# A change to a kernel

A Trainium2 kernel in Tile. Each change is traced through the code before it is run; then its result is given, and at the end why.

## The inputs

From the reference program:

~~~python
kernel_name = 'mk_perceiver_d1_seqx_r8_b6b185'
~~~

The reference program's inputs, by name, type and shape:

~~~text
x: float32 [16, 32, 512]
ctx_4096: float32 [16, 512, 512]
L0_xattn_W_lin1: float32 [64, 256]
L0_xattn_b_lin1: float32 [64]
L0_xattn_W_lin2: float32 [64, 256]
L0_xattn_b_lin2: float32 [64]
L0_xattn_W_conv1: float32 [32, 64]
L0_xattn_W_conv2: float32 [64, 64]
L0_xattn_W_conv3: float32 [32, 128]
L0_attn_norm_w: float32 [512]
L0_attn_in_proj_w: float32 [18560, 512]
L0_attn_conv_w: float32 [10240, 4]
L0_attn_conv_b: float32 [10240]
L0_attn_dt_bias: float32 [128]
L0_attn_A_log: float32 [128]
L0_attn_Dp: float32 [128]
L0_attn_gnorm_w: float32 [8192]
L0_attn_out_proj_w: float32 [512, 8192]
L0_ffn_w1q: float32 [1376, 128]
L0_ffn_a1: float32 [2, 512]
L0_ffn_b1: float32 [1376, 2]
L0_ffn_w3q: float32 [1376, 128]
L0_ffn_a3: float32 [2, 512]
L0_ffn_b3: float32 [1376, 2]
L0_ffn_w2q: float32 [512, 344]
L0_ffn_a2: float32 [2, 1376]
L0_ffn_b2: float32 [512, 2]
~~~

## The kernel

This version passes the check below. Parts that the changes do not touch are left out, as marked.

~~~python
from contextlib import ExitStack
import concourse.bass as bass
import concourse.tile as tile
from concourse import mybir
from concourse.masks import make_identity
from concourse._compat import with_exitstack
F32 = mybir.dt.float32
F16 = mybir.dt.float16
BF16 = mybir.dt.bfloat16
I32 = mybir.dt.int32
AF = mybir.ActivationFunctionType
ALU = mybir.AluOpType
AX = mybir.AxisListType
PSUM = bass.MemoryType.PSUM
DRAM = bass.MemoryType.DRAM
P = 128
B = 16
C = 32
D = 512
NBG = 4
M = 4
K = 10
NG = 12
NGRP = -(-D // NG)
NB = 3
QB = NB * K
NJ = NG // NB
NI = NJ * 4
CB = 3
NCH = -(-NGRP // CB)
CW = CB * NG * K
CN = CB * NG
BITS = 10
EPS = 1e-5
KR = 10
BIG = float(1 << 24)
SM = 1.0 / float(32.0 ** 0.5)
H_M, G_M, SEQ = 128, 8, 32
D_INNER = 8192
NT = D_INNER // P
TG = NT // G_M
HT = 86
NHT = 16
@with_exitstack
def kernel_body(ctx: ExitStack, tc: tile.TileContext, I, out):
    nc = tc.nc
    const = ctx.enter_context(tc.tile_pool(name="const", bufs=1))
    dram = ctx.enter_context(tc.tile_pool(name="dram", bufs=1, space=DRAM))
    id32 = const.tile([P, P], F32, name="id32")
    make_identity(nc, id32)
    ones = const.tile([P, P], F32, name="ones")
    nc.vector.memset(ones, 1.0)
    xt = const.tile([P, NBG, D], F32, name="xt")
    nc.sync.dma_start(out=xt, in_=I["x"].rearrange("(g p) n -> p g n", p=P))
    def rstd_steps(pool, dst, var, k, key):
        t = pool.tile([P, k], F32, tag="rs_t", name=f"rst_{key}")
        nc.vector.tensor_scalar(t, var, EPS, None, ALU.add)
        s = pool.tile([P, k], F32, tag="rs_s", name=f"rss_{key}")
        nc.scalar.activation(s, t, AF.Ln)
        r = pool.tile([P, k], F32, tag="rs_r", name=f"rsr_{key}")
        nc.scalar.activation(r, s, AF.Exp, scale=-0.5)
        yield
        h = pool.tile([P, k], F32, tag="rs_h", name=f"rsh_{key}")
        nc.vector.tensor_tensor(h, r, r, ALU.mult)
        nc.vector.tensor_tensor(h, h, t, ALU.mult)
        nc.vector.tensor_scalar(h, h, -0.5, 1.5, ALU.mult, ALU.add)
        nc.vector.tensor_tensor(dst, r, h, ALU.mult)
    def rstd(*args):
        for _ in rstd_steps(*args):
            pass
    def layernorm_steps(pool, dst, src, key):
        st = pool.tile([P, 6], F32, tag="ln_st", name=f"lnst_{key}")
        nc.vector.bn_stats(st, src)
        mv = pool.tile([P, 2], F32, tag="ln_mv", name=f"lnmv_{key}")
        nc.vector.bn_aggr(mv, st)
        r = pool.tile([P, 1], F32, tag="ln_r", name=f"lnr_{key}")
        yield from rstd_steps(pool, r, mv[:, 1:2], 1, key)
        nc.vector.tensor_scalar(dst, src, mv[:, 0:1], r, ALU.subtract, ALU.mult)
    def layernorm(*args):
        for _ in layernorm_steps(*args):
            pass
    nc.scalar.preload_act_table_set("natural_log_exp_and_others")
    with ExitStack() as cx:
        graph_part(nc, tc, cx, I, dram, id32, ones, xt, layernorm_steps, rstd_steps)
    with ExitStack() as cx:
        scan_part(nc, tc, cx, I, id32, ones, xt, layernorm, rstd)
    with ExitStack() as cx:
        ffn_part(nc, tc, cx, I, id32, xt, layernorm, out)
def node_orders(nc, tc, I, dram, id32):
    own = dram.tile([M * B, KR, D], BF16, name="own")
    others = dram.tile([M * B, KR, D], BF16, name="others")
    with ExitStack() as cx:
        pool = cx.enter_context(tc.tile_pool(name="keys", bufs=1))
        tmp = cx.enter_context(tc.tile_pool(name="keys_tmp", bufs=3))
        ps = cx.enter_context(tc.tile_pool(name="keys_ps", bufs=2, space=PSUM))
        for dst, v, rows in ((own, -1.0, (0, 4)), (others, 1.0, (2, 7))):
            t = pool.tile([M * B, 3, D], BF16, name=f"sign{rows[0]}")
            nc.gpsimd.memset(t, v)
            for r0, n in zip(rows, (2, 3)):
                nc.sync.dma_start(out=dst[:, r0:r0 + n], in_=t[:, :n])
        NX = 3 * B
        X = pool.tile([NX, D], F32, name="X")
        nc.sync.dma_start(out=X, in_=I["coords"])
        mn = pool.tile([NX, 1], F32, name="mn")
        nc.vector.tensor_reduce(mn, X, AX.X, ALU.min)
        mx = pool.tile([NX, 1], F32, name="mx")
        nc.vector.tensor_reduce(mx, X, AX.X, ALU.max)
        rng = pool.tile([NX, 1], F32, name="rng")
        nc.vector.tensor_tensor(rng, mx, mn, ALU.subtract)
        nc.vector.tensor_scalar(rng, rng, 1e-6, None, ALU.add)
        rc = pool.tile([NX, 1], F32, name="rc")
        nc.vector.reciprocal(rc, rng)
        q0 = pool.tile([NX, 1], F32, name="q0")
        nc.vector.tensor_scalar(q0, rc, float(2 ** BITS - 1), None, ALU.mult)
        nrng = pool.tile([NX, 1], F32, name="nrng")
        nc.vector.tensor_scalar(nrng, rng, -1.0, None, ALU.mult)
        top = pool.tile([NX, 1], F32, name="top")
        nc.vector.memset(top, float(2 ** BITS - 1))
        rem = pool.tile([NX, 1], F32, name="rem")
        nc.scalar.activation(rem, q0, AF.Identity, bias=top, scale=nrng)
        scale = pool.tile([NX, 1], F32, name="scale")
        nc.scalar.activation(scale, rem, AF.Identity, bias=q0, scale=rc)
        v = pool.tile([NX, D], F32, name="v")
        nc.vector.tensor_scalar(v, X, mn, scale, ALU.subtract, ALU.mult)
        vi = pool.tile([NX, D], I32, name="vi")
        nc.vector.tensor_copy(vi, v)
        vf = pool.tile([NX, D], F32, name="vf")
        nc.vector.tensor_copy(vf, vi)
        over = pool.tile([NX, D], F32, name="over")
        nc.vector.tensor_tensor(over, vf, v, ALU.is_gt)
        nc.vector.tensor_tensor(vf, vf, over, ALU.subtract)
        nc.vector.tensor_scalar(vf, vf, 0.0, float(2 ** BITS - 1), ALU.max, ALU.min)
        pt = ps.tile([P, 4, NX], F32, tag="pt", name="pt")
        for c in range(4):
            nc.tensor.transpose(pt[:, c, :], vf[:, c * P:(c + 1) * P], id32[:NX, :NX])
        Q = pool.tile([P, 3, 4, B], I32, name="Q")
        nc.vector.tensor_copy(Q.rearrange("p a c b -> p c a b"), pt.rearrange("p c (a b) -> p c a b", a=3))
        N = 4 * B
        XX = pool.tile([P, 3, M, N], I32, name="XX")
        H = [pool.tile([P, 2, N], I32, name=f"H{i}") for i in range(3)]
# ... lines 141 to 147 left out
        def new(key):
            made.append(tmp.tile([P, 2 * N], I32, tag=key, name=f"{key}_{len(made)}"))
            return made[-1]
        def every_bit(src, k):
            m = new("m")
            nc.vector.tensor_scalar(m, src, 31 - k, 31, ALU.logical_shift_left, ALU.arith_shift_right)
            return m
        for k in range(BITS - 1, 0, -1):
            low = (1 << k) - 1
# ... lines 157 to 172 left out
        t = pool.tile([P, 2 * N], I32, name="gray")
# ... lines 174 to 179 left out
        W = M * N
        xx = XX.rearrange("p i m n -> p (i m n)")
        for s, mask in ((16, 0x030000FF), (8, 0x0300F00F), (4, 0x030C30C3), (2, 0x09249249)):
            sp = tmp.tile([P, 3 * W], I32, tag="sp", name=f"sp{s}", bufs=2)
# ... lines 184 to 186 left out
        key = pool.tile([P, W], I32, name="key")
        nc.vector.scalar_tensor_tensor(key, parts[1], 1, parts[2], ALU.logical_shift_left, ALU.bitwise_or)
        nc.vector.scalar_tensor_tensor(key, parts[0], 2, key, ALU.logical_shift_left, ALU.bitwise_or)
        hi = pool.tile([P, W], I32, name="hi")
        nc.vector.tensor_scalar(hi, key, 15, None, ALU.logical_shift_right)
        idx = pool.tile([P, M, 4, B], I32, name="idx")
        nc.gpsimd.iota(idx, pattern=[[0, M], [P, 4], [0, B]], base=0, channel_multiplier=1)
        lo = pool.tile([P, W], I32, name="lo")
        nc.vector.tensor_scalar(lo, key, (1 << 15) - 1, 9, ALU.bitwise_and, ALU.logical_shift_left)
        nc.vector.tensor_tensor(lo, lo, idx.rearrange("p m c b -> p (m c b)"), ALU.bitwise_or)
        keys = []
        for nm, src, scale in (("KH", hi, float(1 << 26)), ("KL", lo, 1.0)):
            t = pool.tile([P, 4, M, B], F32, name=nm)
# ... lines 200 to 204 left out
        for nm, src, n, r0 in (("rh", keys[0], 2, 0), ("rl", keys[1], 3, 4)):
            pr = ps.tile([M * B, D], F32, tag="pr", name=f"p{nm}")
# ... lines 207 to 210 left out
            r = pool.tile([M * B, D], F32, name=nm)
            nc.scalar.copy(r, pr)
            for k in range(n):
                t = pool.tile([M * B, D], BF16, name=f"{nm}{k}")
# ... lines 215 to 220 left out
def graph_part(nc, tc, cx, I, dram, id32, ones, xt, layernorm_steps, rstd_steps):
    gc = cx.enter_context(tc.tile_pool(name="gconst", bufs=1))
    own, others = node_orders(nc, tc, I, dram, id32)
    idb = gc.tile([P, P], BF16, name="idb")
    make_identity(nc, idb)
    id30 = gc.tile([P, QB], F32, name="id30")
# ... lines 227 to 229 left out
    smc = gc.tile([P, 1], F32, name="smc")
    nc.vector.tensor_reduce(smc, id30, AX.X, ALU.add)
    nc.vector.tensor_scalar(smc, smc, SM, None, ALU.mult)
    it2 = gc.tile([P, D], F16, name="it2")
    nc.gpsimd.iota(it2, pattern=[[2, D]], base=-(D - 1), channel_multiplier=0, allow_small_or_imprecise_dtypes=True)
    NQ = NG * K
    mL = gc.tile([P, 4, 32], BF16, name="mL")
    mR = gc.tile([P, NI * QB], BF16, name="mR")
# ... lines 238 to 253 left out
    with tc.tile_pool(name="wprep", bufs=1) as wp, tc.tile_pool(name="wprep_ps", bufs=1, space=PSUM) as wps:
        for L, co in ((1, 32), (2, 64)):
            wa = wp.tile([64, P], F32, name=f"wa{L}")
            nc.sync.dma_start(out=wa, in_=I[f"wlA{L}"])
            wc = wp.tile([64, P], F32, name=f"wc{L}")
            nc.sync.dma_start(out=wc, in_=I[f"wlC{L}"])
            wt = wp.tile([64, co], F32, name=f"wt{L}")
            nc.sync.dma_start(out=wt, in_=I[f"wcT{L}"])
            bl = wp.tile([64, 1], F32, name=f"bl{L}")
            nc.sync.dma_start(out=bl, in_=I[f"bl{L}"])
            npair = co // 32
            pw = wps.tile([P, 4, co], F32, tag="pw", name=f"pw{L}")
            for b in range(4):
# ... lines 267 to 270 left out
            wf = wp.tile([P, 4, co], F32, name=f"wf{L}")
            nc.vector.tensor_copy(wf, pw)
            WA = []
            for k in range(3):
                wk3 = gc.tile([P, 4, 4, co], BF16, name=f"WA{L}_{k}")
                nc.vector.memset(wk3, 0.0)
                for b in range(4):
                    rb = slice(32 * b, 32 * b + 32)
                    nc.vector.tensor_copy(wk3[rb, :, b], wf[rb])
                    if k < 2:
                        nc.vector.tensor_tensor(wf[rb], wf[rb], wk3[rb, :, b], ALU.subtract)
                WA.append(wk3)
            pc = wps.tile([P, co], F32, tag="pc", name=f"pc{L}")
# ... lines 284 to 289 left out
            WC = gc.tile([P, npair, P], F32, name=f"WC{L}")
            nc.vector.memset(WC, 0.0)
            for b in range(4):
                pr, k = divmod(b * co, P)
                nc.vector.tensor_copy(WC[32 * b:32 * b + 32, pr, k:k + co], pc[32 * b:32 * b + 32, :])
            wt4 = wp.tile([64, P], F32, name=f"wtr{L}")
# ... lines 296 to 298 left out
            pb = wps.tile([P, 1], F32, tag="pb", name=f"pb{L}")
            nc.tensor.matmul(pb, lhsT=wt4, rhs=bl, start=True, stop=True)
            HB = gc.tile([P, 1], F32, name=f"HB{L}")
            nc.vector.tensor_copy(HB, pb)
            layers.append((L, co, npair, WA, WC, HB))
        W3 = gc.tile([P, 4, P], F32, name="W3")
        nc.vector.memset(W3, 0.0)
        for b in range(4):
            cols = slice(32 * b, 32 * b + 32)
            for j in range(2):
                nc.sync.dma_start(out=W3[cols, j, cols], in_=I["wc3T"][32 * j:32 * j + 32])
            nc.sync.dma_start(out=W3[64 * (b % 2):64 * (b % 2) + 64, 2 + b // 2, cols], in_=I["wc3T"][64:128])
    keep = cx.enter_context(tc.tile_pool(name="gkeep", bufs=1))
    big = cx.enter_context(tc.tile_pool(name="gbig", bufs=1))
    wk = cx.enter_context(tc.tile_pool(name="gwk", bufs=2))
    sm = cx.enter_context(tc.tile_pool(name="gsm", bufs=3))
    ps_s = cx.enter_context(tc.tile_pool(name="gps_s", bufs=2, space=PSUM))
    ps_2 = cx.enter_context(tc.tile_pool(name="gps_2", bufs=2, space=PSUM))
    ps_1 = cx.enter_context(tc.tile_pool(name="gps_1", bufs=1, space=PSUM))
    rank = keep.tile([P, 4, M, B], F32, name="rank")
    DD = [keep.tile([P, 4, CW + 8], F16, name=f"DD{k}") for k in range(3)]
    DX = [keep.tile([P, 4, 4, CW], F16, name=f"DX{k}") for k in range(3)]
    EN = [keep.tile([P, NI, 32], F32, name=f"EN{k}") for k in range(2)]
    for t in (*DD, *DX, *EN):
        nc.gpsimd.memset(t, 0.0)
    F0 = [keep.tile([P, D], F32, name=f"F0_{g}") for g in range(NBG)]
    F1 = [keep.tile([P, D], F32, name=f"F1_{g}") for g in range(NBG)]
    KS = []
    for k in range(2):
        kl = keep.tile([P, M, D], BF16, name=f"kl{k}")
        kr = keep.tile([P, D], BF16, name=f"kr{k}")
        nc.gpsimd.memset(kl, 0.0)
        nc.gpsimd.memset(kr, 1.0)
        KS.append((kl, kr))
    def load_keys(b):
        kl, kr = KS[b % 2]
        for m in range(M):
            nc.sync.dma_start(out=kr[32 * m:32 * m + KR], in_=others[m * B + b])
            nc.sync.dma_start(out=kl[32 * m:32 * m + KR, m], in_=own[m * B + b])
    def compare(b, c, m):
        kl, kr = KS[b % 2]
        t = ps_1.tile([P, D], F32, tag="misc", bufs=2, name=f"kd{b}_{m}_{c}")
        nc.tensor.matmul(t, lhsT=kl[:, m, c * P:(c + 1) * P], rhs=kr, start=True, stop=True)
        sg = wk.tile([P, D], BF16, tag="sgn", name=f"sgn{b}_{m}_{c}", bufs=1)
        nc.scalar.activation(sg, t, AF.Sign, accum_out=rank[:, c, m, b:b + 1])
    def prep(g, layer):
        L, co, npair, WA, WC, HB = layers[layer]
        key = f"{L}_{g}"
        src = (F0, F1)[layer][g]
        if layer == 0:
            load_keys(4 * g)
            yield from layernorm_steps(sm, src, xt[:, g], f"g{g}")
        dC = dram.tile([P, D], F32, name=f"dC{key}")
        nc.sync.dma_start(out=dC, in_=src)
        pf = ps_1.tile([P, 4, P], F32, tag="misc", bufs=2, name=f"pf{key}")
        for c in range(4):
            nc.tensor.transpose(pf[:, c], src[:, c * P:(c + 1) * P], id32)
        FT = wk.tile([P, 4, P], F32, tag="FT", name=f"FT{key}", bufs=1)
        nc.scalar.copy(FT, pf)
        yield
        F3 = [wk.tile([P, 4, P], BF16, tag=f"F3_{k}", name=f"F3_{k}{key}", bufs=1) for k in range(3)]
        for k in range(3):
            nc.vector.tensor_copy(F3[k], FT)
            if k < 2:
                nc.vector.tensor_tensor(FT, FT, F3[k], ALU.subtract)
                yield
        c16 = wk.tile([P, D], F16, tag="c16", name=f"c16{key}", bufs=1)
        nc.vector.tensor_copy(c16, src)
        yield
        c32 = wk.tile([P, D], F32, tag="c32", name=f"c32{key}", bufs=1)
        nc.vector.tensor_copy(c32, c16)
        yield
        hc = wk.tile([P, npair, D], F32, tag="hc", name=f"hc{key}")
        for pr in range(npair):
            ph = ps_1.tile([P, D], F32, tag="misc", bufs=2, name=f"ph{key}_{pr}")
            nc.tensor.matmul(ph, lhsT=WC[:, pr], rhs=c32, start=True, stop=True)
            nc.scalar.activation(hc[:, pr], ph, AF.Identity, bias=HB)
            yield
        crep = big.tile([P, 4, D], F32, tag="crep", name=f"crep{key}", bufs=2)
        later = []
        def copies():
            for b in range(4):
                for m in range(M):
                    r = 32 * b + 8 * m
                    nc.sync.dma_start(
                        out=crep[r:r + 8], in_=dC[32 * b:32 * b + 32].rearrange("(h c) n -> c h n", h=4)
                    )
        later.append([1, copies])
        def tick():
            for t in list(later):
                t[0] -= 1
                if t[0] <= 0:
                    later.remove(t)
                    t[1]()
        yield
        fs = big.tile([P, 4, D + 4], F32, tag="fs", name=f"fs{key}", bufs=2)
        pend = []
        def place():
            b, c, ohs, pp = pend.pop()
            for m, oh in ohs:
                for k in range(3):
                    nc.tensor.matmul(
                        pp[32 * m:32 * m + 32, :], lhsT=F3[k][:, c, 32 * b:32 * b + 32], rhs=oh,
                        start=(c == 0 and k == 0), stop=(c == 3 and k == 2),
                    )
            if c < 3:
                return
            so = wk.tile([P, D], F32, tag="so", name=f"so{key}_{b}", bufs=2)
            nc.scalar.copy(so, pp)
            dS = dram.tile([P, D], F32, name=f"dS{key}_{b}")
            def store():
                nc.sync.dma_start(out=dS, in_=so)
                later.append([3, spread])
            def spread():
                for m in range(M):
                    r = 32 * b + 8 * m
                    nc.sync.dma_start(
                        out=fs[r:r + 8, :, :D], in_=dS[32 * m:32 * m + 32].rearrange("(h c) n -> c h n", h=4)
                    )
            later.append([2, store])
        for b in range(4):
            if layer == 0:
                for n in range(4 * M):
                    compare(4 * g + b, *divmod(n, M))
                    if pend:
                        place()
                    if n == 8 and b < 3:
                        load_keys(4 * g + b + 1)
                    tick()
                    yield
            pp = None
            for c in range(4):
                ohs = []
                for m in range(M):
                    oh = wk.tile([P, D], BF16, tag="oh", name=f"oh{key}_{b}_{m}_{c}", bufs=8)
                    nc.vector.tensor_scalar(
                        oh, it2, rank[:, c, m, 4 * g + b:4 * g + b + 1], None, ALU.is_equal
                    )
                    ohs.append((m, oh))
                    if m == 1:
                        tick()
                        yield
                if pend:
                    place()
                if c == 0:
                    pp = ps_1.tile([P, D], F32, tag="misc", bufs=2, name=f"pp{key}_{b}")
                pend.append((b, c, ohs, pp))
                tick()
                yield
        place()
        while later:
            tick()
            yield
        nc.vector.tensor_copy(fs[:, :, D:], fs[:, :, D - 1:D].to_broadcast([P, 4, 4]))
        made[key] = (fs, crep, hc)
    def piece(at, ch, slot):
        fs, crep, _ = made[at]
        d = DD[slot][:, :, :CW].rearrange("p h (n j) -> p h n j", j=K)
        n0, n1 = ch * CN, min((ch + 1) * CN, D)
        half = K // 2
        if ch == 0:
            for n in range(half):
                k = n + half + 1
                cen = crep[:, :, n:n + 1]
                nc.gpsimd.tensor_tensor(
                    d[:, :, n, :k], fs[:, :, :k], cen.to_broadcast([P, 4, k]), ALU.subtract
                )
                if k < K:
                    nc.gpsimd.tensor_tensor(
                        d[:, :, n, k:], fs[:, :, k - 1:k].to_broadcast([P, 4, K - k]),
                        cen.to_broadcast([P, 4, K - k]), ALU.subtract,
                    )
        m0 = max(n0, half)
        a = fs[:, :, m0 - half:n1 - half]
        win = bass.AP(a.tensor, a.offset, [*a.ap, (1, K)])
        nc.gpsimd.tensor_tensor(
            d[:, :, m0 - n0:n1 - n0], win,
            crep[:, :, m0:n1].unsqueeze(3).to_broadcast([P, 4, n1 - m0, K]), ALU.subtract,
        )
        for b in range(4):
            rb = slice(32 * b, 32 * b + 32)
            nc.sync.dma_start(out=DX[slot][rb, :, b], in_=DD[slot][rb, :, :CW])
    tails = []
    live = {}
    state = {}
    def begin(at):
        g, layer = order[at]
        L, co, npair, WA, WC, HB = layers[layer]
        key = keys[at]
        per = 4 // npair
        nst = -(-NGRP // per)
        mxo = wk.tile([P, npair, D], F32, tag="mxo", name=f"mxo{key}")
        stats = wk.tile([P, npair, nst, 6], F32, tag="stats", name=f"stats{key}")
        state[at] = key, co, npair, WA, made[key][2], per, mxo, stats
    def at_piece(at, gi):
        ch, r = divmod(gi, CB)
        return (at * NCH + ch) % 3, r * NQ
    def scores(at, gi):
        slot, c1 = at_piece(at, gi)
        d, dx = DD[slot], DX[slot]
        s = ps_s.tile([P, 512], F32, tag="s", name=f"s{at}_{gi}")[:, :NI * QB]
        nc.tensor.matmul(
            s, lhsT=mL.rearrange("p i q -> p (i q)"), rhs=mR, start=True, stop=False, skip_group_check=True
        )
        for j in range(NJ):
            c0 = c1 + j * QB
            for h in range(4):
                rh = slice(32 * h, 32 * h + 32)
                nc.tensor.matmul(
                    s[rh, j * 4 * QB:(j + 1) * 4 * QB].rearrange("p (b q) -> p b q", b=4),
                    lhsT=d[:, h, c0:c0 + 32], rhs=dx[:, h, :, c0:c0 + QB],
                    start=False, stop=(j == NJ - 1), skip_group_check=True,
                )
        live["s", at, gi] = s
    def greatest(at, gi):
        c = sm.tile([P, NI], BF16, tag="c", name=f"c{at}_{gi}")
        nc.vector.tensor_reduce(
            c, live["s", at, gi].rearrange("p (i q) -> p i q", q=QB), AX.X, ALU.max, negate=True
        )
        live["c", at, gi] = c
    def expo(at, gi):
        s, c = live.pop(("s", at, gi)), live.pop(("c", at, gi))
        nc.tensor.matmul(
            s, lhsT=idb, rhs=c.unsqueeze(2).to_broadcast([P, NI, QB]), start=False, stop=True,
            skip_group_check=True,
        )
        e = sm.tile([P, NI, QB], F32, tag="e1", name=f"e1{at}_{gi}", bufs=3)
        nc.scalar.activation(e, s.rearrange("p (i q) -> p i q", q=QB), AF.Exp, scale=smc)
        live["e1", at, gi] = e
    def weights(at, gi):
        e = live.pop(("e1", at, gi))
        z = sm.tile([P, NI], F32, tag="z", name=f"z{at}_{gi}")
        nc.vector.tensor_reduce(z, e, AX.X, ALU.add)
        rz = sm.tile([P, NI], F32, tag="rz", name=f"rz{at}_{gi}")
        nc.vector.reciprocal(rz, z)
        en = EN[(at * NGRP + gi) % 2]
        nc.gpsimd.tensor_tensor(en[:, :, :QB], e, rz.unsqueeze(2).to_broadcast([P, NI, QB]), ALU.mult)
    def turn(at, gi):
        e = sm.tile([P, NI, 32], F32, tag="e2", name=f"e2{at}_{gi}", bufs=2)
        en = EN[(at * NGRP + gi) % 2]
        nc.vector.transpose(e.rearrange("p i q -> p (i q)"), en.rearrange("p i q -> p (i q)"))
        live["e2", at, gi] = e
    def mapped(at, gi):
        key, co, npair, WA = state[at][:4]
        slot, c1 = at_piece(at, gi)
        d = DD[slot]
        us = sm.tile([P, NJ, 4 * co], F32, tag="us", name=f"us{at}_{gi}", bufs=4)
        u = None
        nj = NJ // npair
        for j in range(NJ):
            c0 = c1 + j * QB
            jj = j % nj
            if jj == 0:
                u = ps_2.tile([P, nj, 4 * co], F32, tag="u", name=f"u{at}_{gi}_{j}")
            for k in range(3):
                for h in range(4):
                    rh = slice(32 * h, 32 * h + 32)
                    nc.tensor.matmul(
                        u[rh, jj], lhsT=d[:, h, c0:c0 + 32], rhs=WA[k][:, h].rearrange("p b o -> p (b o)"),
                        start=(jj == 0 and k == 0), stop=(k == 2), skip_group_check=True,
                    )
            if jj == nj - 1:
                nc.scalar.copy(us[:, j - jj:j + 1], u)
        live["us", at, gi] = us
    def outputs(at, gi):
        key, co, npair, WA, hc, per = state[at][:6]
        us, e = live.pop(("us", at, gi)), live.pop(("e2", at, gi))
        slot = gi % per
        if slot == 0:
            live["h", at] = ps_2.tile([P, npair, per * NQ], F32, tag="h", name=f"h{at}_{gi}")
        h = live["h", at]
        for j in range(NJ):
            for b in range(4):
                pr, r = divmod(b * co, P)
                q0 = slot * NQ + j * QB
                nc.tensor.matmul(
                    h[r:r + co, pr, q0:q0 + QB], lhsT=us[:, j, b * co:(b + 1) * co],
                    rhs=e[:, 4 * j + b, :QB], start=True, stop=True,
                )
        if slot == per - 1 or gi == NGRP - 1:
            live["full", at, gi] = h
    def reduce(at, gi):
        key, co, npair, WA, hc, per, mxo, stats = state[at]
        h = live.pop(("full", at, gi), None)
        if h is None:
            return
        f0 = (gi - gi % per) * NG
        nn = min((gi + 1) * NG, D) - f0
        hs = sm.tile([P, npair, per * NG, K], F32, tag="hs", name=f"hs{at}_{gi}", bufs=1)
        nc.vector.tensor_tensor(
            hs[:, :, :nn], h[:, :, :nn * K].rearrange("p r (n j) -> p r n j", j=K),
            hc[:, :, f0:f0 + nn].unsqueeze(3).to_broadcast([P, npair, nn, K]), ALU.add,
        )
        nc.vector.tensor_reduce(mxo[:, :, f0:f0 + nn], hs[:, :, :nn], AX.X, ALU.max)
        for pr in range(npair):
            nc.vector.bn_stats(stats[:, pr, gi // per], hs[:, pr, :nn].rearrange("p n j -> p (n j)"))
        if gi == NGRP - 1:
            tails.append(end(at))
    def end(at):
        g, layer = order[at]
        key, co, npair, WA, hc, per, mxo, stats = state.pop(at)
        res = []
        for pr in range(npair):
            mv = sm.tile([P, 2], F32, tag="mv", name=f"mv{key}_{pr}")
            nc.vector.bn_aggr(mv, stats[:, pr].rearrange("p k s -> p (k s)"))
            r = sm.tile([P, 1], F32, tag="hr", name=f"hr{key}_{pr}")
            yield from rstd_steps(sm, r, mv[:, 1:2], 1, f"h{key}_{pr}")
            dst = F1[g] if layer == 0 else wk.tile([P, D], F32, tag=f"F2_{pr}", name=f"F2_{key}_{pr}", bufs=1)
            yield from lrelu_norm(dst, mxo[:, pr], mv[:, 0:1], r, f"{key}_{pr}")
            res.append(dst)
        if layer == 1:
            yield from finish(g, res)
    def lrelu_norm(dst, src, mean, r, key):
        t = wk.tile([P, D], F32, tag="lr", name=f"lr{key}", bufs=1)
        nc.vector.tensor_scalar(t, src, mean, r, ALU.subtract, ALU.mult)
        yield
        nc.vector.scalar_tensor_tensor(dst, t, 0.2, t, ALU.mult, ALU.max)
        yield
    def finish(g, F2):
        p3 = ps_1.tile([P, D], F32, tag="misc", bufs=2, name=f"p3_{g}")
        for j, f in enumerate((F0[g], F1[g], *F2)):
            nc.tensor.matmul(p3, lhsT=W3[:, j], rhs=f, start=(j == 0), stop=(j == 3))
        h3 = wk.tile([P, D], F32, tag="h3", name=f"h3_{g}", bufs=1)
        nc.scalar.copy(h3, p3)
        yield
        n3 = wk.tile([P, D], F32, tag="n3", name=f"n3_{g}", bufs=1)
        yield from layernorm_steps(sm, n3, h3, f"f{g}")
        yield
        nc.vector.scalar_tensor_tensor(n3, n3, 0.2, n3, ALU.mult, ALU.max)
        nc.vector.tensor_tensor(xt[:, g], xt[:, g], n3, ALU.add)
    made = {}
    order = [(0, 0), (1, 0), (0, 1), (1, 1), (2, 0), (3, 0), (2, 1), (3, 1)]
    keys = [f"{layers[layer][0]}_{g}" for g, layer in order]
    for _ in prep(*order[0]):
        pass
    for ch in range(2):
        piece(keys[0], ch, ch)
    def goes_on(at, part):
        if tails:
            if next(tails[0], tails) is tails:
                tails.pop()
            return
        if at + 1 >= len(order) or part <= 0:
            return
        if at + 1 not in ahead:
            ahead[at + 1] = [prep(*order[at + 1]), 0, 113 if order[at + 1][1] == 0 else 47]
        a = ahead[at + 1]
        while a[1] < a[2] * part:
            next(a[0], None)
            a[1] += 1
    ahead = {}
    blocks = [(at, gi) for at in range(len(order)) for gi in range(NGRP)]
    with tc.manual_schedule():
        for it in range(len(blocks) + 4):
            def do(step, lag):
                if 0 <= it - lag < len(blocks):
                    step(*blocks[it - lag])
            at, gi = blocks[it] if it < len(blocks) else (len(order), 0)
            if gi == 0 and it < len(blocks):
                begin(at)
            part = (gi - 6) / (NGRP - 12)
            do(expo, 1)
            do(turn, 3)
            do(scores, 0)
            do(reduce, 4)
            goes_on(at, part)
            do(greatest, 0)
            do(mapped, 0)
            do(weights, 1)
            do(outputs, 3)
            goes_on(at, part + 0.5 / (NGRP - 12))
            if it < len(blocks) and gi % CB == 0:
                p = at * NCH + gi // CB + 2
                to, ch = divmod(p, NCH)
                if to < len(order):
                    if ch == 0:
                        for _ in ahead[to][0]:
                            pass
                    piece(keys[to], ch, p % 3)
        for t in tails:
            for _ in t:
                pass
def scan_part(nc, tc, cx, I, id32, ones, xt, layernorm, rstd):
    sc = cx.enter_context(tc.tile_pool(name="sconst", bufs=1))
    wk = cx.enter_context(tc.tile_pool(name="swk", bufs=2))
    sm = cx.enter_context(tc.tile_pool(name="ssm", bufs=3))
    wpool = cx.enter_context(tc.tile_pool(name="sw", bufs=4))
    ps_p = cx.enter_context(tc.tile_pool(name="sps_p", bufs=2, space=PSUM))
    ps_m = cx.enter_context(tc.tile_pool(name="sps_m", bufs=2, space=PSUM))
    ps_y = cx.enter_context(tc.tile_pool(name="sps_y", bufs=2, space=PSUM))
    ps_o = cx.enter_context(tc.tile_pool(name="sps_o", bufs=2, space=PSUM))
    def load(name, shape):
        t = sc.tile(shape, F32, name=f"t_{name}")
        nc.sync.dma_start(out=t, in_=I[name])
        return t
    nw = load("norm_w", [P, 4])
    cw = load("conv_w", [P, 80, 4])
# ... lines 696 to 698 left out
    def bcast(name):
        t = sc.tile([P, H_M], F32, name=f"t_{name}")
        nc.sync.dma_start(out=t, in_=I[name].partition_broadcast(P))
        return t
    dtb = bcast("dt_bias")
    al = bcast("A_log")
    le = sc.tile([P, P], F32, name="le")
    gt = sc.tile([P, P], F32, name="gt")
# ... lines 707 to 714 left out
    hT = sc.tile([P, 4, D], F32, name="hT")
    u = sc.tile([P, 4, D], F32, name="u")
    for q in range(4):
        layernorm(sm, u[:, q], xt[:, q], f"s{q}")
        nc.gpsimd.tensor_tensor(xt[:, q], xt[:, q], u[:, q], ALU.add)
        sq = wk.tile([P, D], F32, tag="usq", name=f"usq{q}")
        ms = sm.tile([P, 1], F32, tag="ms", name=f"ms{q}")
        nc.scalar.activation(sq, u[:, q], AF.Square, accum_out=ms)
        nc.vector.tensor_scalar(ms, ms, 1.0 / D, None, ALU.mult)
        r = sm.tile([P, 1], F32, tag="msr", name=f"msr{q}")
        rstd(sm, r, ms, 1, f"ms{q}")
        nc.vector.tensor_scalar(u[:, q], u[:, q], r, None, ALU.mult)
    for k in range(4):
        pt = ps_m.tile([P, 4, P], F32, tag="m", name=f"pt{k}")
        for q in range(4):
            nc.tensor.transpose(pt[:, q], u[:, q, k * P:(k + 1) * P], id32)
        nc.vector.tensor_scalar(hT[:, k], pt.rearrange("p q t -> p (q t)"), nw[:, k:k + 1], None, ALU.mult)
    def project(t, tag):
        w = wpool.tile([P, 4, P], F32, tag="win", name=f"win{tag}", bufs=6)
        nc.sync.dma_start(out=w, in_=I["in_proj"][t])
        pp = ps_p.tile([P, D], F32, tag="p", name=f"pp{tag}")
        for k in range(4):
            nc.tensor.matmul(pp, lhsT=w[:, k], rhs=hT[:, k], start=(k == 0), stop=(k == 3))
        return pp
    def convolve(dst, t, tag):
        pp = project(NT + t, f"c{tag}")
        y = wk.tile([P, B, SEQ], F32, tag="cy", name=f"cy{tag}", bufs=3)
        nc.scalar.activation(
            y.rearrange("p b s -> p (b s)"), pp, AF.Identity, bias=cb[:, t:t + 1], scale=cw[:, t, 3:4]
        )
        pv = pp.rearrange("p (b s) -> p b s", b=B)
        for sh in (1, 2, 3):
            nc.vector.scalar_tensor_tensor(
                y[:, :, sh:], pv[:, :, :SEQ - sh], cw[:, t, 3 - sh:4 - sh], y[:, :, sh:], ALU.mult, ALU.add
            )
        nc.scalar.activation(dst, y.rearrange("p b s -> p (b s)"), AF.Silu)
    wdt = wpool.tile([P, 4, P], F32, tag="win", name="wdt", bufs=6)
    nc.sync.dma_start(out=wdt, in_=I["in_proj"][2 * NT + 16])
    pd = ps_m.tile([P, 4, H_M], F32, tag="m", name="pd")
    for q in range(4):
# ... lines 755 to 758 left out
    dt = sc.tile([P, 4, H_M], F32, name="dt")
    dA = sc.tile([P, 4, H_M], F32, name="dA")
    with tc.tile_pool(name="soft", bufs=1) as sp:
        xd = sp.tile([P, 4, H_M], F32, name="xd")
        nc.vector.tensor_tensor(xd, pd, dtb.unsqueeze(1).to_broadcast([P, 4, H_M]), ALU.add)
        ab = sp.tile([P, 4, H_M], F32, name="ab")
        nc.scalar.activation(ab, xd, AF.Abs)
        e = sp.tile([P, 4, H_M], F32, name="e")
        nc.scalar.activation(e, ab, AF.Exp, scale=-1.0)
        s = sp.tile([P, 4, H_M], F32, name="s")
        nc.vector.tensor_scalar(s, e, 2.0, None, ALU.add)
        nc.vector.reciprocal(s, s)
        nc.vector.tensor_tensor(s, s, e, ALU.mult)
        s2 = sp.tile([P, 4, H_M], F32, name="s2")
        nc.vector.tensor_tensor(s2, s, s, ALU.mult)
        acc = sp.tile([P, 4, H_M], F32, name="acc")
        nc.vector.tensor_scalar(acc, s2, 2.0 / 17.0, None, ALU.mult)
        for n in range(15, 2, -2):
            nc.vector.scalar_tensor_tensor(acc, acc, 2.0 / n, s2, ALU.add, ALU.mult)
        nc.vector.scalar_tensor_tensor(acc, acc, 2.0, s, ALU.add, ALU.mult)
        nc.vector.scalar_tensor_tensor(dt, xd, 0.0, acc, ALU.max, ALU.add)
        ea = sp.tile([P, H_M], F32, name="ea")
        nc.scalar.activation(ea, al, AF.Exp)
# ... lines 782 to 784 left out
    CB = sc.tile([P, G_M, 4, P], F32, name="CB")
    with tc.tile_pool(name="bc", bufs=2) as bp:
        for g in range(G_M):
            Bg = bp.tile([P, D], F32, tag="Bg", name=f"Bg{g}")
            convolve(Bg, NT + g, f"B{g}")
            Cg = bp.tile([P, D], F32, tag="Cg", name=f"Cg{g}")
            convolve(Cg, NT + G_M + g, f"C{g}")
            pc = ps_m.tile([P, 4, P], F32, tag="m", name=f"pcb{g}")
            for q in range(4):
                tq = slice(q * P, (q + 1) * P)
                nc.tensor.matmul(pc[:, q], lhsT=Bg[:, tq], rhs=Cg[:, tq], start=True, stop=True)
            nc.vector.tensor_tensor(CB[:, g], pc, le.unsqueeze(1).to_broadcast([P, 4, P]), ALU.mult)
    big = cx.enter_context(tc.tile_pool(name="sbig", bufs=2))
    def inner(g):
        gs = big.tile([P, TG, D], F32, tag="gs", name=f"gs{g}")
        hid = big.tile([P, TG, D], F32, tag="hid", name=f"hid{g}")
        for i in range(TG):
            t = g * TG + i
            pg = project(t, f"g{t}")
            nc.scalar.activation(gs[:, i], pg, AF.Silu)
            convolve(hid[:, i], t, f"h{t}")
        return gs, hid
    def mix(g, gs, hid):
        ssq = wk.tile([P, D], F32, tag="ssq", name=f"ssq{g}")
        for i in range(TG):
            t = g * TG + i
            pt = ps_m.tile([P, 4, P], F32, tag="m", name=f"pht{t}")
            for q in range(4):
                nc.tensor.transpose(pt[:, q], hid[:, i, q * P:(q + 1) * P], id32)
            hd = sm.tile([P, 4, 2, 64], F32, tag="hd", name=f"hd{t}")
# ... lines 815 to 818 left out
            py = ps_y.tile([P, 4, P], F32, tag="y", name=f"py{t}")
            for j in range(2):
                h = 2 * t + j
                lw = sm.tile([P, 4, P], F32, tag="lw", name=f"lw{h}")
# ... lines 823 to 826 left out
                pl = ps_m.tile([P, 4, P], F32, tag="m", name=f"pl{h}")
                for q in range(4):
                    nc.tensor.matmul(pl[:, q], lhsT=lw[:, q], rhs=le, start=True, stop=True)
                el = sm.tile([P, 4, P], F32, tag="el", name=f"el{h}")
# ... lines 831 to 841 left out
            else:
                sq = wk.tile([P, D], F32, tag="sq", name=f"sq{t}")
# ... lines 844 to 847 left out
    def close(g, gs, ssq):
        pn = ps_y.tile([P, 4], F32, tag="y", name=f"pn{g}")
        for q in range(4):
            nc.tensor.matmul(pn[:, q:q + 1], lhsT=ssq[:, q * P:(q + 1) * P], rhs=ones[:, 0:1], start=True, stop=True)
        mean = sm.tile([P, 4], F32, tag="gm", name=f"gm{g}")
        nc.vector.tensor_scalar(mean, pn, 1.0 / (TG * P), None, ALU.mult)
        rs = sm.tile([P, 4], F32, tag="gr", name=f"gr{g}")
        rstd(sm, rs, mean, 4, f"gn{g}")
        wo = []
        for i in range(TG):
            w = wpool.tile([P, D], F32, tag="wo", name=f"wo{g}_{i}", bufs=TG + 2)
            nc.sync.dma_start(out=w, in_=I["out_proj"][g * TG + i])
            wo.append(w)
        for q in range(4):
            po = ps_o.tile([P, D], F32, tag="o", name=f"po{g}_{q}")
# ... lines 863 to 873 left out
def ffn_part(nc, tc, cx, I, id32, xt, layernorm, out):
    fc = cx.enter_context(tc.tile_pool(name="fconst", bufs=1))
    wk = cx.enter_context(tc.tile_pool(name="fwk", bufs=2))
    sm = cx.enter_context(tc.tile_pool(name="fsm", bufs=3))
    ps = cx.enter_context(tc.tile_pool(name="fps", bufs=2, space=PSUM))
    ps1 = cx.enter_context(tc.tile_pool(name="fps1", bufs=1, space=PSUM))
    NH = HT * NHT
# ... lines 881 to 884 left out
    ):
        w[name] = fc.tile(shape, F32, name=f"f_{name}")
        nc.sync.dma_start(out=w[name], in_=I[name])
    v = fc.tile([P, 4, D], F32, name="v")
    for q in range(4):
        layernorm(sm, v[:, q], xt[:, q], f"ff{q}")
    vT = fc.tile([P, 4, D], F32, name="vT")
    for k in range(4):
        pt = ps.tile([P, 4, P], F32, tag="t", name=f"fpt{k}")
# ... lines 894 to 896 left out
    vs = fc.tile([P, D], F32, name="vs")
# ... lines 898 to 901 left out
    for n in ("1", "3"):
        pa = ps1.tile([2, D], F32, tag="lo", name=f"pa{n}")
        for k in range(4):
            nc.tensor.matmul(pa, lhsT=w[f"a{n}T"][:, k], rhs=vT[:, k], start=(k == 0), stop=(k == 3))
        low[n] = fc.tile([2, D], F32, name=f"low{n}")
        nc.vector.tensor_scalar(low[n], pa, 0.5, None, ALU.mult)
    gsum = fc.tile([HT, 4, D], F32, name="gsum")
    pa2 = ps1.tile([2, D], F32, tag="lo2", name="pa2")
    for t in range(NHT):
        cols = slice(t * HT, (t + 1) * HT)
        pp = {}
        for n in ("1", "3"):
            pp[n] = ps.tile([HT, D], F32, tag=f"p{n}", name=f"fp{n}_{t}")
            nc.tensor.matmul(pp[n], lhsT=w[f"w{n}T"][:, cols], rhs=vs, start=True, stop=False)
            nc.tensor.matmul(pp[n], lhsT=w[f"b{n}T"][:, cols], rhs=low[n], start=False, stop=True)
        sg = wk.tile([HT, D], F32, tag="sg", name=f"sg{t}")
        nc.scalar.activation(sg, pp["1"], AF.Silu)
        r = t % 4
        gt = gsum[:, r] if t < 4 else wk.tile([HT, D], F32, tag="gt", name=f"gt{t}")
# ... lines 921 to 924 left out
    low2 = fc.tile([2, D], F32, name="low2")
    nc.vector.tensor_scalar(low2, pa2, 0.5, None, ALU.mult)
    for q in range(4):
        tq = slice(q * P, (q + 1) * P)
        po = ps.tile([P, D], F32, tag="t", name=f"fpo{q}")
# ... lines 930 to 932 left out
        o = wk.tile([P, D], F32, tag="fo", name=f"fo{q}")
# ... lines 934 to 942 left out
        at = [perm.index(m) for m in range(M)]
# ... lines 944 to 966 left out
def kernel(**inputs):
# ... lines 968 to 971 left out
    aps = {
        k: nc.dram_tensor(f"in_{k}", v.shape, mybir.dt.from_np(v.dtype), kind="ExternalInput").ap()
        for k, v in arrays.items()
    }
    out = nc.dram_tensor("out", (B * C, D), F32, kind="ExternalOutput").ap()
# ... lines 977 to 981 left out
~~~

## The check

Each version is built for the chip and then run in the instruction-level simulator with its race detector on. The run must end, and the outputs must be finite and agree with the reference within bounds. A version can fail by a data race, a semaphore race, a deadlock, NaN or inf, wrong values, a read of memory that it has not written, or a refusal by the build. The simulator fills memory that was never written with NaN and refuses most reads of bytes that still belong to an earlier tile. Tile gives a tile its slot at its first write; tiles of one tag take their slots in the order in which the code first writes them, while other ready work may be reordered; a deadlock over slots is found when the kernel is built.

## Change 1, to the kernel above

~~~diff
--- before.py
+++ after.py
@@ -41,6 +41,8 @@
 TG = NT // G_M
 HT = 86
 NHT = 16
+LEAD = 5
+PREP = 45
 @with_exitstack
 def kernel_body(ctx: ExitStack, tc: tile.TileContext, I, out):
     nc = tc.nc
@@ -341,12 +343,23 @@
         nc.tensor.matmul(t, lhsT=kl[:, m, c * P:(c + 1) * P], rhs=kr, start=True, stop=True)
         sg = wk.tile([P, D], BF16, tag="sgn", name=f"sgn{b}_{m}_{c}", bufs=1)
         nc.scalar.activation(sg, t, AF.Sign, accum_out=rank[:, c, m, b:b + 1])
+    ranked = [0]
+    def rank_step():
+        n = ranked[0]
+        if n == 4 * M * B:
+            return
+        b, k = divmod(n, 4 * M)
+        if n == 0:
+            load_keys(0)
+        compare(b, *divmod(k, M))
+        if k == 4 and b + 1 < B:
+            load_keys(b + 1)
+        ranked[0] += 1
     def prep(g, layer):
         L, co, npair, WA, WC, HB = layers[layer]
         key = f"{L}_{g}"
         src = (F0, F1)[layer][g]
         if layer == 0:
-            load_keys(4 * g)
             yield from layernorm_steps(sm, src, xt[:, g], f"g{g}")
         dC = dram.tile([P, D], F32, name=f"dC{key}")
         nc.sync.dma_start(out=dC, in_=src)
@@ -417,15 +430,8 @@
                     )
             later.append([2, store])
         for b in range(4):
-            if layer == 0:
-                for n in range(4 * M):
-                    compare(4 * g + b, *divmod(n, M))
-                    if pend:
-                        place()
-                    if n == 8 and b < 3:
-                        load_keys(4 * g + b + 1)
-                    tick()
-                    yield
+            while ranked[0] < 4 * M * (4 * g + b + 1):
+                yield False
             pp = None
             for c in range(4):
                 ohs = []
@@ -441,7 +447,7 @@
                 if pend:
                     place()
                 if c == 0:
-                    pp = ps_1.tile([P, D], F32, tag="misc", bufs=2, name=f"pp{key}_{b}")
+                    pp = ps_1.tile([P, D], F32, tag="pp", name=f"pp{key}_{b}")
                 pend.append((b, c, ohs, pp))
                 tick()
                 yield
@@ -451,12 +457,13 @@
             yield
         nc.vector.tensor_copy(fs[:, :, D:], fs[:, :, D - 1:D].to_broadcast([P, 4, 4]))
         made[key] = (fs, crep, hc)
-    def piece(at, ch, slot):
+    def differences(at, ch, r, slot):
         fs, crep, _ = made[at]
         d = DD[slot][:, :, :CW].rearrange("p h (n j) -> p h n j", j=K)
-        n0, n1 = ch * CN, min((ch + 1) * CN, D)
+        n0, first = ch * CN, ch * CN + r * NG
+        n1 = min(first + NG, D)
         half = K // 2
-        if ch == 0:
+        if first == 0:
             for n in range(half):
                 k = n + half + 1
                 cen = crep[:, :, n:n + 1]
@@ -468,16 +475,17 @@
                         d[:, :, n, k:], fs[:, :, k - 1:k].to_broadcast([P, 4, K - k]),
                         cen.to_broadcast([P, 4, K - k]), ALU.subtract,
                     )
-        m0 = max(n0, half)
+        m0 = max(first, half)
         a = fs[:, :, m0 - half:n1 - half]
         win = bass.AP(a.tensor, a.offset, [*a.ap, (1, K)])
         nc.gpsimd.tensor_tensor(
             d[:, :, m0 - n0:n1 - n0], win,
             crep[:, :, m0:n1].unsqueeze(3).to_broadcast([P, 4, n1 - m0, K]), ALU.subtract,
         )
-        for b in range(4):
-            rb = slice(32 * b, 32 * b + 32)
-            nc.sync.dma_start(out=DX[slot][rb, :, b], in_=DD[slot][rb, :, :CW])
+        if n1 == D or r == CB - 1:
+            for b in range(4):
+                rb = slice(32 * b, 32 * b + 32)
+                nc.sync.dma_start(out=DX[slot][rb, :, b], in_=DD[slot][rb, :, :CW])
     tails = []
     live = {}
     state = {}
@@ -525,10 +533,13 @@
         e = sm.tile([P, NI, QB], F32, tag="e1", name=f"e1{at}_{gi}", bufs=3)
         nc.scalar.activation(e, s.rearrange("p (i q) -> p i q", q=QB), AF.Exp, scale=smc)
         live["e1", at, gi] = e
-    def weights(at, gi):
+    def sums(at, gi):
         e = live.pop(("e1", at, gi))
         z = sm.tile([P, NI], F32, tag="z", name=f"z{at}_{gi}")
         nc.vector.tensor_reduce(z, e, AX.X, ALU.add)
+        live["z", at, gi] = e, z
+    def shares(at, gi):
+        e, z = live.pop(("z", at, gi))
         rz = sm.tile([P, NI], F32, tag="rz", name=f"rz{at}_{gi}")
         nc.vector.reciprocal(rz, z)
         en = EN[(at * NGRP + gi) % 2]
@@ -565,7 +576,7 @@
         us, e = live.pop(("us", at, gi)), live.pop(("e2", at, gi))
         slot = gi % per
         if slot == 0:
-            live["h", at] = ps_2.tile([P, npair, per * NQ], F32, tag="h", name=f"h{at}_{gi}")
+            live["h", at] = ps_1.tile([P, npair, per * NQ], F32, tag="h", name=f"h{at}_{gi}")
         h = live["h", at]
         for j in range(NJ):
             for b in range(4):
@@ -629,23 +640,25 @@
     made = {}
     order = [(0, 0), (1, 0), (0, 1), (1, 1), (2, 0), (3, 0), (2, 1), (3, 1)]
     keys = [f"{layers[layer][0]}_{g}" for g, layer in order]
-    for _ in prep(*order[0]):
-        pass
-    for ch in range(2):
-        piece(keys[0], ch, ch)
-    def goes_on(at, part):
+    for done in prep(*order[0]):
+        if done is False:
+            rank_step()
+    for gi in range(LEAD):
+        differences(keys[0], *divmod(gi, CB), gi // CB)
+    def steps(at, slots):
         if tails:
             if next(tails[0], tails) is tails:
                 tails.pop()
             return
-        if at + 1 >= len(order) or part <= 0:
+        if at + 1 >= len(order):
             return
         if at + 1 not in ahead:
-            ahead[at + 1] = [prep(*order[at + 1]), 0, 113 if order[at + 1][1] == 0 else 47]
+            ahead[at + 1] = [prep(*order[at + 1]), PREP]
         a = ahead[at + 1]
-        while a[1] < a[2] * part:
-            next(a[0], None)
-            a[1] += 1
+        for _ in range(2 if a[1] > slots else 1):
+            if next(a[0], None) is False:
+                break
+            a[1] -= 1
     ahead = {}
     blocks = [(at, gi) for at in range(len(order)) for gi in range(NGRP)]
     with tc.manual_schedule():
@@ -656,25 +669,26 @@
             at, gi = blocks[it] if it < len(blocks) else (len(order), 0)
             if gi == 0 and it < len(blocks):
                 begin(at)
-            part = (gi - 6) / (NGRP - 12)
             do(expo, 1)
             do(turn, 3)
             do(scores, 0)
             do(reduce, 4)
-            goes_on(at, part)
+            rank_step()
             do(greatest, 0)
             do(mapped, 0)
-            do(weights, 1)
+            do(sums, 1)
+            steps(at, NGRP - LEAD - 1 - gi)
+            do(shares, 1)
+            if ranked[0] < 8 * 4 * M:
+                rank_step()
             do(outputs, 3)
-            goes_on(at, part + 0.5 / (NGRP - 12))
-            if it < len(blocks) and gi % CB == 0:
-                p = at * NCH + gi // CB + 2
-                to, ch = divmod(p, NCH)
-                if to < len(order):
-                    if ch == 0:
-                        for _ in ahead[to][0]:
-                            pass
-                    piece(keys[to], ch, p % 3)
+            if it + LEAD < len(blocks):
+                to, g2 = blocks[it + LEAD]
+                ch, r = divmod(g2, CB)
+                if g2 == 0:
+                    for _ in ahead[to][0]:
+                        pass
+                differences(keys[to], ch, r, (to * NCH + ch) % 3)
         for t in tails:
             for _ in t:
                 pass
~~~

### Trace

1. Hunks in order.
 - Constants `LEAD = 5`, `PREP = 45`.
 - `rank_step` takes over the `compare` calls and `load_keys`; it touches `KS`, `rank`, tags `misc` and `sgn`.
 - `prep` loses its first `load_keys` and its compare loop, and gains `yield False` until `ranked[0]` is large enough.
 - `pp` moves to its own tag `pp` in `ps_1`.
 - `piece` becomes `differences`, one group of 12 points at a time into `DD`, with the `DX` DMAs at the end of a chunk.
 - `weights` splits into `sums` and `shares`, passing `live["z", ...]`.
 - `h` moves from `ps_2` (2 slots) to `ps_1` (1 slot).
 - The start-up runs `prep(*order[0])` with ranking, then five `differences`.
 - `goes_on` becomes `steps`, without the `part <= 0` test.
 - The main loop calls the new functions, and drains `prep` when block `it + LEAD` has `g2 == 0`.

2. PSUM banks. Does the new layout fit in 8? Before: `s` 2, `u` 2, `h` 2, `misc` 2. After: `s` 2, `u` 2, `misc` 2, `pp` 1, `h` 1. `h` holds 480 fp32 for either `npair` (1 x 4 x 120 or 2 x 2 x 120), which is 1920 bytes, within one 2 KiB bank. The total is 8.

3. Single `h` slot. Is the old tile read before the next one is written? For per = 4, group 3 is written by `outputs` at it = 6 and reduced at it = 7. `do(reduce, 4)` stands before `do(outputs, 3)`, so group 4 first writes its new `h` after that read. At the end of a block row, group 42 is reduced at it = 46, ahead of the next row's group 0 outputs at it = 46. The order holds.

4. Single `pp` slot. `place()` for (b, c = 3) runs at c = 0 of b + 1 and issues `nc.scalar.copy(so, pp)`. The new `pp` gets its first matmul at c = 1. The last one is copied by the final `place()`. At most 8 `oh` tiles are pending, matching `bufs=8`.

5. Could a drain spin for ever on `yield False`? Start-up brings `ranked[0]` to 64. In row 0 two steps run per trip, so 128 is reached at it = 31. `order[1]` = (1, 0) needs 16*8 = 128 and is drained at it = 38. `order[4]` = (2, 0) needs 192 and is drained at it = 167; one step per trip from it = 32 gives 256 by about it = 159. (3, 0) needs 256, also present. The loops end.

6. Keys. `load_keys(b + 1)` is issued at k = 4 of b, into the buffer last used by b - 1, whose sixteen compares were issued before. `load_keys(0)` precedes compare 0. The semaphores for these overlaps are Tile's.

7. `differences` indices. NGRP = 43, NCH = 15. First trips: gi 0 to 4 fill chunk 0 and two thirds of chunk 1, and it = 0 supplies group 5. Last chunk: ch = 14, r = 0, first = 504, n1 = 512, so `n1 == D` triggers the DMAs. Slot reuse: chunk ch begins at it = 3ch - 5, while chunk ch - 3 was last used by group 3ch - 7. 15 is a multiple of 3, so rows join without a slot clash. All of `DD` and `DX` is memset beforehand, so the two extra `lhsT` columns are at least written.

8. `steps` and the inputs of `prep`. `goes_on` returned for `part <= 0`, that is gi up to 6. That test is gone. Which data did it guard? `order` is (0,0), (1,0), (0,1), and so on. `prep(0, 1)` is ahead work during at = 1 and reads `src = (F0, F1)[layer][g]`, here `F1[0]`.
 The only writer of `F1[0]` is `end(0)`, through `dst = F1[g] if layer == 0` and `lrelu_norm`. `end` is put in `tails` by `reduce(0, 42)`, with lag 4: it = 42 + 4 = 46, which is at = 1, gi = 3.

9. By hand at it = 43: at = 1, gi = 0. `tails` is empty, since `reduce` handles group 39 here. `at + 1` = 2 is below 8, and 2 is not in `ahead`, so `ahead[2] = [prep(0, 1), 45]`. `slots` = 43 - 5 - 1 - 0 = 37, and 45 > 37, so two `next` calls run.
 The first call, with layer 1, skips the layernorm and issues `nc.sync.dma_start(out=dC, in_=src)` and four `nc.tensor.transpose(pf[:, c], src[...], id32)`. `F1[0]` has had no write at that moment: the memset loop covers only `DD`, `DX`, `EN`, and `F1` is merely created by `keep.tile`. At it = 44 and 45 further calls cast the resulting `FT` and `c16`.
 Only at it = 46 does the tail begin, so the write of `F1[0]` comes three or more trips later in code order. Dependencies follow code order, so no edge makes these reads wait for that write; it becomes a later write after a read.

10. Does something else delay `prep(0, 1)`? Its `ranked` wait stands in the `for b` loop, long after the source reads, and 64 is met anyway. The `tails` test cannot help, because the tail does not exist yet at gi 0 to 2. The fault is certain. `prep(1, 1)`, started at it = 86, reads `F1[1]` the same way before its tail at it = 89.

11. A related place: `hc` in `wk` has 2 slots. At at = 1 six `next` calls happen by gi = 2 (a[1] runs 45, 43, 41, 39). Layer 1's yields are FT, k = 0, k = 1, c16, c32, then `hc`, so the sixth call first writes the third `hc` at it = 45. The first `hc` is still read by `reduce(0, 42)` at it = 46. In code order the slot is wanted before its last reader. On the engines ScalarE could stall while VectorE reaches that reduce, since group 42's `us` and `e2` were already issued; so an engine cycle does not follow. Whether the builder in `manual_schedule` refuses this order is not settled by the printed code, so a slot deadlock is possible rather than certain.

12. `sums` and `shares`: `z` has 3 slots and is consumed in the same trip. The `prep` VectorE work between them uses other tags. The operand memories are unchanged, with GpSimd still reading SBUF `e` and `rz`.

13. Weighing. Banks, ranking counts and `DD` reuse hold. The certain fault is the read of `F1[0]` by the DMA and transposes at it = 43, before any write of that tile. The `hc` slot order is a second, less certain fault that the build could report as a deadlock. The expected outcome is failure by a read of never-written memory.

Verdict before the run: it reads memory that it has not written, or goes out of bounds (chance of passing: 3 in 100).

### Result

The version read memory that it had not written, or went out of bounds.

~~~text
RuntimeError: Attempt to read data for sbuf tensor F1_0_747 (id: 198) accessed memory that's uninitialized
~~~

## Trying a fix

Steps 8 and 9 found this fault. The message's F1_0 is `F1[0]`, read by `prep(0, 1)` at it = 43, before its tail begins at it = 46. The repair must hold `prep` back for gi 0 to 2 of each row after the first, which also settles step 11.

~~~diff
--- before.py
+++ after.py
@@ -651,5 +651,5 @@
                 tails.pop()
             return
-        if at + 1 >= len(order):
+        if at + 1 >= len(order) or (at > 0 and slots > NGRP - LEAD - 4):
             return
         if at + 1 not in ahead:
~~~

`slots` is 37 - gi, so the bound 34 blocks gi 0 to 2. At gi = 3 `reduce` has filled `tails`, which then bars `prep` for 4 trips after layer 0 and 10 after layer 1. From gi = 13, 24 slots at two calls each still cover 45, and the drain catches any rest. The third `hc` now follows its slot's last read. Single `pp` and `h` slots count out; an unseen second fault is the remaining risk. Chance of passing: 88 in 100.

The patched version passed the check.

The pass confirms that the source is written before `prep` reads it. The patch cures the fault; a chip was not used. "must hold `prep` back for gi 0 to 2 of each row after the first" asks too much: only rows 1, 2, 5 and 6 prepare layer 1. Rows 3 and 4 give up early `prep` calls needlessly; testing `order[at + 1][1]` too would spare them.

## Why change 1 failed

Tile's dependencies follow traced order, so a read traced before its only write cannot wait for it; the check's rule against reading unwritten memory then decides. In the earlier kernel the `part` test covered the trips before the tail existed, and the priority of `tails` covered those after. A chip would be harmed: layer 1 would use stale bytes as features (not run).

The trace in hindsight. Step 9 decided it, with step 8 supplying the writer; 45 > 37 and it = 43 against 46 recount correctly.

Step 8 is false in part: "returned for `part <= 0`, that is gi up to 6" holds for the first call. The second adds 0.5/31, so it passes at gi = 6.

Step 7's "chunk ch begins at it = 3ch - 5" fails at the row seam: the next row's chunk 0 begins at gi = 38, not 40, in the trip of group 38, chunk 12's last. The reads of that group are still issued first.

Step 11's `hc` order (write at it = 45, last read at 46) is right. The failing version was built and reached the simulator, so the build reported no slot deadlock, a point that step 11 left open. Whether the run would have stalled there was not seen. The patched version lacks that order, since `prep(0, 1)` starts at gi = 7.

To carry over. When a software pipeline's start condition for the next stage is replaced, find the trip in which the lagged tail writes that stage's input, and compare it with the trip of the first read. A test for a non-empty tail list does not protect trips before the tail is queued.
